# A change to a kernel

A Trainium2 kernel in raw Bass. Each change is traced through the code before it is run; then its result is given, and at the end why.

## The inputs

The reference program's inputs, by name, type and shape:

~~~text
x: float32 [1, 4096, 512]
ctx_1024: float32 [1, 3202, 512]
itok_BxS2_4_31999: int32 [1, 3202]
ctxb_2048x64: float32 [1, 3202, 64]
L0_xattn_A: float32 [64, 64]
L0_xattn_Bmat: float32 [512, 64]
L0_xattn_Cmat: float32 [64, 512]
L0_xattn_W_in: float32 [512, 512]
L0_xattn_b_in: float32 [512]
L0_xattn_W_qkv: float32 [1536, 512]
L0_xattn_b_qkv: float32 [1536]
L0_xattn_W_o: float32 [512, 512]
L0_xattn_b_o: float32 [512]
L0_xattn_W_prog: float32 [512, 64]
L0_xattn_b_prog: float32 [512]
L0_xattn_g1: float32 [512]
L0_xattn_beta1: float32 [512]
L0_xattn_g2: float32 [512]
L0_xattn_beta2: float32 [512]
~~~

## The kernel

This version passes the check below. Parts that the changes do not touch are left out, as marked.

~~~python
from contextlib import ExitStack
import concourse.bass as bass
from concourse import mybir
F32 = mybir.dt.float32
F32R = mybir.dt.float32r
I32 = mybir.dt.int32
ALU = mybir.AluOpType
ACT = mybir.ActivationFunctionType
AX_X = mybir.AxisListType.X
P = 128
T = 4096
KEYS = 3202
NT = -(-KEYS // P)
KPAD = NT * P
H = 512
FC = H // P
NH = 8
HD = H // NH
SD = 64
EPS = 1e-5
SCALE = HD ** -0.5
GT = 2
GW = GT * P
X_G = T // GW
C_G = KPAD // GW
NG = X_G + C_G
QB = 512
QT = QB // P
PAIRS = NH // 2
BLOCKS = T // QB
UNITS = BLOCKS * PAIRS
NJ = NT // 2
PAD_SCORE = -2.0 ** 100
TAIL = 6 * QB
TAIL_N = KEYS - TAIL
NM = 6 * QT + 2
M_BEFORE = [[], [0 + 1], [4], [6], [8], [10], [12], [14], [16], [18], [20], [22], []]
M_MID = [[], [2], [], [], [], [24], [25], [], [], [], [], [], []]
M_AFTER = [[0], [3], [5], [7], [9], [11], [13], [15], [17], [19], [21], [23], []]
M_ORDER = [m for j in range(NJ) for m in M_BEFORE[j] + M_MID[j] + M_AFTER[j]]
V_TILES = [11, 13, 15, 17, 19, 21, 23, 24, 25]
P_TILES = [t for t in range(NT) if t not in V_TILES]
PT_SLOTS = 4
LCH = 16
NCH = T // LCH
TOL2 = 2.0 ** -38
MOD_LO = 96
def wait(eng, sem, value):
    if value > 0:
        eng.wait_ge(sem, value)
def projected(n):
    return 4 * (n + 1) if n < X_G else 4 * X_G + 6 * (n + 1 - X_G)
def added_by(n):
    u, t = divmod(n, NT)
    tiles = V_TILES if t in V_TILES else P_TILES
    return t in V_TILES, len(tiles) * u + tiles.index(t) + 1
def build(nc, x, ctx, ctxb, w_qkv_t, w_o_t, w_in, bmat, w_prog_t, a_t, cmat, cols, bo_rows, b_prog, out):
    es = ExitStack()
    with es:
        base = -(-nc.sbuf_base // 32) * 32
        es.enter_context(nc.sbuf_tensor("arena", [P, 53200], F32))
        def at(name, shape, offset, dt=F32):
            return nc.alloc_sbuf_tensor_at(name, shape, dt, offset=base + 4 * offset)
        def sem(name):
            return es.enter_context(nc.semaphore(name))
        q_scratch = nc.dram_tensor("q_scratch", [BLOCKS, 2, PAIRS, P, QB], F32).ap()
        o_scratch = nc.dram_tensor("o_scratch", [BLOCKS, 2, PAIRS, P, QB], F32).ap()
        VV = PAIRS * 2 * KPAD
        RR = VV + NT * H
        kk = at("kk", [P, PAIRS, 2, KPAD], 0, F32R)
        v = at("v", [P, NT, H], VV)
        w3 = at("w3", [P, 3, FC, H], VV)
        win_sb = at("win_sb", [P, FC, H], VV + 12 * H)
        b_sb = at("b_sb", [P, FC, SD], VV + 16 * H)
        xs = (at("xs0", [P, GT, H], RR + 10240), at("xs1", [P, GT, H], VV + 24 * H))
        wkv = at("wkv", [P, 2, 2, FC, H], RR, F32R)
        n0 = at("n0", [P, 2, FC, GW], RR + 8192, F32R)
        def wq(lo):
            return kk[:, 0, lo, 0:FC * H].rearrange("p (c n) -> p c n", c=FC)
        def q_stage(slot, lo):
            return kk[:, 1 + slot, lo, 0:FC * GW].rearrange("p (c k) -> p c k", c=FC)
        def n_part(slot, lo):
            return kk[:, :, lo, TAIL:KPAD] if slot else n0[:, lo]
        qh = [at("qh0", [P, QB], RR + 11264, F32R)] + [at(f"qh{i}", [P, QB], RR + QB * (i - 1), F32R) for i in (1, 2, 3)]
        ql = [at(f"ql{i}", [P, QB], RR + 1536 + QB * i, F32R) for i in (0, 1)]
        sh = [at(f"sh{i}", [P, QB], RR + 2560 + QB * i, F32R) for i in (0, 1)]
        ost = at("ost", [P, 2, QB], RR + 3584, F32R)
        pt = at("pt", [P, PT_SLOTS, 2 * QB], RR + 4608)
        accv = at("accv", [P, 2 * QB], RR + 8704)
        accp = at("accp", [P, 2 * QB], RR + 9728)
        oraw = at("oraw", [P, QB], RR + 10752)
        mxp = at("mxp", [P, QT, HD + 1], RR + 11776)
        mx_part = at("mx_part", [P, QT, 2, 7], RR + 12040)
        rden = at("rden", [P, QB], RR + 12096)
        ones_row = at("ones_row", [P, P], RR + 12608, F32R)
        ident = at("ident", [P, P], RR + 12736)
        ones = at("ones", [P, HD], RR + 12864)
        w_u = at("w_u", [P, FC, SD], RR + 12928)
        col = at("col", [P, 8, FC], RR + 13184)
        small = at("small", [P, 48], RR + 13216)
        stats = small[:, 0:12].rearrange("p (t s) -> p t s", t=GT)
        mv = small[:, 12:16].rearrange("p (t s) -> p t s", t=GT)
        ve = small[:, 16:18]
        yi = small[:, 18:20].bitcast(I32)
        ya = small[:, 20:24].rearrange("p (s t) -> p s t", s=2)
        yb = small[:, 24:26]
        nmr = small[:, 26:30].rearrange("p (s t) -> p s t", s=2)
# ... lines 108 to 146 left out
        s_to = s_all[:, 1:T + 1].rearrange("p (c k) -> p k c", k=LCH)
        g1, be1, g2, be2, bq, bk, bv_, bin_ = (col[:, i, :] for i in range(8))
        ps = es.enter_context(nc.psum_tensor("ps", [P, 8, 512], F32))
        cols_loaded = sem("cols_loaded"); w_loaded = [sem("wq_loaded"), sem("wk_loaded"), sem("wv_loaded")]
        win_loaded = sem("win_loaded")
        consts = sem("consts"); ones_set = sem("ones_set")
        bias_mm = sem("bias_mm"); bias_ready = sem("bias_ready")
        wu_mm = sem("wu_mm"); wu_raw = sem("wu_raw"); cu_mm = sem("cu_mm"); wu_ready = sem("wu_ready")
        wq_hi = sem("wq_hi"); wq_lo = sem("wq_lo"); w_scaled = sem("w_scaled"); wkv_hi = sem("wkv_hi"); wkv_lo = sem("wkv_lo")
        xs_loaded = [sem("xs_loaded_0"), sem("xs_loaded_1")]
        ln_step = sem("ln_step"); ln_ready = sem("ln_ready"); normed = sem("normed"); turned = sem("turned")
        n_hi = sem("n_hi"); n_ready = sem("n_ready"); proj_done = sem("proj_done")
        q_hi = sem("q_hi"); q_ready = sem("q_ready"); q_stored = [sem("q_stored_0"), sem("q_stored_1")]
        v_ready = sem("v_ready"); k_hi = sem("k_hi"); k_ready = sem("k_ready")
        qh_loaded = [sem(f"qh_loaded_{i}") for i in range(4)]; ql_loaded = [sem(f"ql_loaded_{i}") for i in range(2)]
        max_done = sem("max_done"); max_taken = sem("max_taken"); max_ready = sem("max_ready")
        max_turned = sem("max_turned"); shift_ready = sem("shift_ready")
        scored = sem("scored"); exped = sem("exped"); pv_done = sem("pv_done")
        added_v = sem("added_v"); added_p = sem("added_p"); summed = sem("summed"); sum_spread = sem("sum_spread")
# ... lines 166 to 179 left out
        s_hi = sem("s_hi"); s_lo = sem("s_lo"); f_done = sem("f_done"); f_added = sem("f_added"); stored = sem("stored")
        block = es.enter_context(nc.Block())
        def halves(ap):
            return ap.rearrange("p (c k) -> p c k", c=2)
        def scan_halves():
            return ((h, slice(h * NCH // 2, (h + 1) * NCH // 2)) for h in (0, 1))
        @block.sync
        def _(sp):
            def load_xs(n):
                wait(sp, turned, 2 * (n - 1))
                src = x.rearrange("(g t p) f -> g p t f", p=P, t=GT)[n] if n < X_G \
                    else ctx.rearrange("(g t p) f -> g p t f", p=P, t=GT)[n - X_G]
                sp.dma_start(xs[n % 2][:, :, :], src).then_inc(xs_loaded[n % 2], 16)
            def store_q(n):
                sp.wait_ge(q_ready, FC * (n + 1))
                b, half = n // 2, n % 2
                for lo in (0, 1):
                    sp.dma_start(q_scratch[b, lo].rearrange("c p k -> p c k")[:, :, half * GW:(half + 1) * GW],
                                 q_stage(n % 2, lo).bitcast(F32)).then_inc(q_stored[n % 2], 16)
            def load_qh(w):
                b, p = divmod(w, PAIRS)
                sp.dma_start(qh[w % 4][:, :].bitcast(F32), q_scratch[b, 0, p]).then_inc(qh_loaded[w % 4], 16)
            def load_ql(w):
                b, p = divmod(w, PAIRS)
                sp.dma_start(ql[w % 2][:, :].bitcast(F32), q_scratch[b, 1, p]).then_inc(ql_loaded[w % 2], 16)
            sp.dma_start(col[:, :, :], cols).then_inc(cols_loaded, 16)
            load_xs(0)
            sp.dma_start(w3[:, 0], w_qkv_t[:, 0]).then_inc(w_loaded[0], 16)
            load_xs(1)
            sp.dma_start(b_sb[:, :, :], bmat).then_inc(win_loaded, 16)
            sp.dma_start(win_sb[:, :, :], w_in).then_inc(win_loaded, 16)
            sp.dma_start(w3[:, 1], w_qkv_t[:, 1]).then_inc(w_loaded[1], 16)
            sp.dma_start(w3[:, 2], w_qkv_t[:, 2]).then_inc(w_loaded[2], 16)
            for n in range(2, NG):
                load_xs(n)
                if n - 2 < X_G:
                    store_q(n - 2)
                if n == X_G + 4:
                    for half in (0, 1):
                        sp.wait_ge(q_stored[half], 32 * (X_G // 2))
                    load_qh(0)
            sp.wait_ge(proj_done, projected(NG - 1))
            load_ql(0)
            for w in (1, 2, 3):
                load_qh(w)
            def store_o(u):
                b, p = divmod(u, PAIRS)
                sp.wait_ge(o_lo, u + 1)
                sp.dma_start(o_scratch[b].rearrange("l c p k -> c p l k")[p], ost[:, :, :].bitcast(F32)).then_inc(o_stored, 16)
            def load_og(d):
                for lo in (0, 1):
                    src = o_scratch[d // 2, lo].rearrange("c p k -> p c k")[:, :, (d % 2) * GW:(d % 2 + 1) * GW]
                    sp.dma_start(og[:, d % 2, lo].bitcast(F32), src).then_inc(og_loaded[d % 2], 16)
            def load_x2(d):
                sp.dma_start(xb[:, d % 2], x.rearrange("(g t p) f -> g p t f", p=P, t=GT)[d])\
                    .then_inc(x2_loaded[d % 2], 16)
            for u in range(UNITS):
                wait(sp, scored, NT * u)
                if u + 1 < UNITS:
                    load_ql(u + 1)
# ... lines 240 to 257 left out
            for half in (0, 1):
                sp.dma_start(at_sb[:, half * SD:(half + 1) * SD], a_t).then_inc(mod_loaded, 16)
            store_o(UNITS - 1)
            sp.wait_ge(o_stored, 16 * UNITS)
# ... lines 262 to 272 left out
        def _(pool):
            nc.gpsimd.memset(ident[:, :], 0.0).then_inc(consts, 1)
            pool.wait_ge(consts, 1)
            nc.gpsimd.affine_select(out=ident[:, :], in_=ident[:, :], compare_op=ALU.not_equal, fill=1.0,
                                    base=0, pattern=[[-1, P]], channel_multiplier=1).then_inc(consts, 1)
            nc.gpsimd.memset(ones[:, :], 1.0)
            nc.gpsimd.memset(mxp[:, :, :], 0.0)
            nc.gpsimd.memset(pad[:, :], PAD_SCORE)
            nc.gpsimd.memset(ones_row[:, :].bitcast(F32), 0.0).then_inc(ones_set, 1)
            pool.wait_ge(ones_set, 1)
            nc.gpsimd.memset(pad[0:KEYS - (NT - 1) * P, :], 0.0)
            nc.gpsimd.memset(ones_row[0:1, :].bitcast(F32), 1.0)
            nc.gpsimd.memset(ones_row[HD:HD + 1, :].bitcast(F32), 1.0).then_inc(ones_set, 1)
            pool.wait_ge(ones_set, 2)
            for w in (1, 2):
                pool.wait_ge(bias_mm, w + 1)
                for c in range(FC):
                    nc.gpsimd.tensor_scalar(w3[:, w, c], w3[:, w, c], g1[:, c:c + 1], None, ALU.mult)\
                        .then_inc(w_scaled, 1)
                for c in range(FC):
                    pool.wait_ge(wkv_hi, FC * (w - 1) + (c + 1))
                    nc.gpsimd.tensor_tensor(wkv[:, w - 1, 1, c], w3[:, w, c], wkv[:, w - 1, 0, c].bitcast(F32),
                                            ALU.subtract).then_inc(wkv_lo, 1)
            pool.wait_ge(proj_done, projected(NG - 1))
            for slot in (0, 1):
                ins = nc.gpsimd.memset(sh[slot][:, :].bitcast(F32), 0.0)
            ins.then_inc(ones_set, 1)
            def add_tile(u, t):
                n = NT * u + t
                pool.wait_ge(exped, n + 1)
                if t == P_TILES[0]:
                    wait(pool, summed, u)
                    nc.gpsimd.tensor_copy(accp[:, :], pt[:, n % PT_SLOTS]).then_inc(added_p, 1)
                else:
                    pool.wait_ge(added_p, added_by(n)[1] - 1)
                    nc.gpsimd.tensor_tensor(accp[:, :], accp[:, :], pt[:, n % PT_SLOTS], ALU.add).then_inc(added_p, 1)
            def low_o(u):
                pool.wait_ge(o_hi, u + 1)
                nc.gpsimd.tensor_tensor(ost[:, 1], oraw[:, :], ost[:, 0].bitcast(F32), ALU.subtract).then_inc(o_lo, 1)
            for u in range(UNITS):
                for t in P_TILES:
                    add_tile(u, t)
                    if t == 16 and u > 0:
                        low_o(u - 1)
            low_o(UNITS - 1)
            pool.wait_ge(bo_ready, 1)
            for d in range(X_G):
                pool.wait_ge(x2_loaded[d % 2], 16 * (d // 2 + 1))
                for t in range(GT):
                    ins = nc.gpsimd.tensor_tensor(xb[:, d % 2, t], xb[:, d % 2, t], bo[:, :], ALU.add)
                ins.then_inc(xb_ready, 1)
            for d in range(X_G):
                pool.wait_ge(s_hi, d + 1)
                nc.gpsimd.tensor_tensor(s1[SD:2 * SD, d % 2], s_all[:, d * GW + 1:(d + 1) * GW + 1],
                                        s1[0:SD, d % 2].bitcast(F32), ALU.subtract).then_inc(s_lo, 1)
        @block.scalar
        def _(act):
            def norm(n):
                act.wait_ge(ln_ready, n + 1)
                for t in range(GT):
                    ins = nc.scalar.activation(xs[n % 2][:, t], xs[n % 2][:, t], ACT.Identity,
                                               bias=nmr[:, n % 2, t:t + 1], scale=ya[:, n % 2, t:t + 1])
                ins.then_inc(normed, 1)
            def high_n(n):
                if n > 1:
                    act.wait_ge(proj_done, projected(n - 2))
                for k in (0, 1):
                    act.wait_ge(turned, 2 * n + (k + 1))
                    nc.scalar.activation(n_part(n % 2, 0)[:, 2 * k:2 * k + 2], halves(ps[:, k, :]), ACT.Copy)\
                        .then_inc(n_hi, 1)
            def high_q(n):
                wait(act, q_stored[n % 2], 32 * (n // 2))
                if n == 0:
                    act.wait_ge(bias_ready, 1)
                for c in range(FC):
                    act.wait_ge(proj_done, projected(n - 1) + (c + 1))
                    nc.scalar.activation(q_stage(n % 2, 0)[:, c], ps[:, 2 + c, 0:GW], ACT.Identity,
                                         bias=bqkv[:, 0, c:c + 1]).then_inc(q_hi, 1)
            def take_v(g, t):
                act.wait_ge(proj_done, projected(X_G + g - 1) + (1, 4)[t])
                nc.scalar.activation(v[:, GT * g + t], ps[:, 7, :], ACT.Copy).then_inc(v_ready, 1)
            def high_k(g, c):
                act.wait_ge(proj_done, projected(X_G + g - 1) + (2, 3, 5, 6)[c])
                nc.scalar.activation(kk[:, c, 0, g * GW:(g + 1) * GW], ps[:, 2 + c % 3, 0:GW], ACT.Identity,
                                     bias=bqkv[:, 1, c:c + 1]).then_inc(k_hi, 1)
            act.wait_ge(cols_loaded, 16)
            act.wait_ge(w_loaded[0], 16)
            for c in range(FC):
                nc.scalar.activation(wq(0)[:, c], w3[:, 0, c], ACT.Identity, scale=g1[:, c:c + 1]).then_inc(wq_hi, 1)
            norm(0)
            norm(1)
            high_n(0)
            for n in range(NG):
                if n + 2 < NG:
                    norm(n + 2)
                if n + 1 < NG:
                    high_n(n + 1)
                if n < X_G:
                    high_q(n)
                    if 5 <= n < 13:
                        w, c = divmod(n - 5, FC)
                        act.wait_ge(w_scaled, n - 4)
                        nc.scalar.activation(wkv[:, w, 0, c], w3[:, w + 1, c], ACT.Copy).then_inc(wkv_hi, 1)
                else:
                    g = n - X_G
                    if g == 0:
                        act.wait_ge(bias_ready, 2)
                        act.wait_ge(wkv_lo, 2 * FC)
                    take_v(g, 0)
                    high_k(g, 0)
                    high_k(g, 1)
                    take_v(g, 1)
                    high_k(g, 2)
                    high_k(g, 3)
            def shift(w):
                act.wait_ge(max_turned, w + 1)
                if w == 0:
                    act.wait_ge(ones_set, 3)
                nc.scalar.activation(sh[w % 2][0:HD + 1, :], ps[0:HD + 1, 7, :], ACT.Copy, scale=-1.0)\
                    .then_inc(shift_ready, 1)
            def exp_tile(u, t):
                n = NT * u + t
                act.wait_ge(scored, n + 1)
                if n >= PT_SLOTS:
                    act.wait_ge(pv_done, n - PT_SLOTS + 1)
                    by_v, count = added_by(n - PT_SLOTS)
                    act.wait_ge(added_v if by_v else added_p, count)
                b = 2 * (t % 2)
                src = ps[:, b:b + 2, :].rearrange("p a k -> p (a k)")
# ... lines 402 to 404 left out
                else:
                    nc.scalar.activation(pt[:, n % PT_SLOTS], src, ACT.Exp, scale=SCALE).then_inc(exped, 1)
            def take_o(u):
                act.wait_ge(pv_done, NT * (u + 1))
                wait(act, o_lo, u)
                nc.scalar.activation(oraw[:, :], ps[:, 6, :], ACT.Copy).then_inc(o_taken, 1)
            def high_o(u):
                act.wait_ge(o_scaled, u + 1)
                wait(act, o_stored, 16 * u)
                nc.scalar.activation(ost[:, 0], oraw[:, :], ACT.Copy).then_inc(o_hi, 1)
            shift(0)
# ... lines 416 to 431 left out
            def norm2(d):
                act.wait_ge(ln2_ready, d + 1)
                wait(act, n2_turned, 2 * d)
                for t in range(GT):
                    ins = nc.scalar.activation(xn[:, t], x1[:, GT * d + t], ACT.Identity,
                                               bias=nmr[:, d % 2, t:t + 1], scale=ya[:, d % 2, t:t + 1])
                ins.then_inc(normed2, 1)
            def take_n2(d):
                wait(act, u_done, d - 1)
                for k in (0, 1):
                    act.wait_ge(n2_turned, 2 * d + (k + 1))
                    nc.scalar.activation(nt[:, d % 2, 2 * k:2 * k + 2], halves(ps[:, 4 + k, :]), ACT.Copy)\
                        .then_inc(n2t_ready, 1)
            def take_u(d):
                act.wait_ge(u_done, d + 1)
                nc.scalar.activation(u_all[:, d * GW:(d + 1) * GW], ps[0:SD, 6, 0:GW], ACT.Identity,
                                     bias=cu[:, 0:1]).then_inc(u_ready, 1)
            for d in range(X_G):
                norm2(d)
# ... lines 451 to 471 left out
            for d in range(X_G):
                wait(act, f_done, GT * (d - 1))
                src = s_all[:, d * GW + 1:(d + 1) * GW + 1]
                nc.scalar.activation(s1[0:SD, d % 2], src, ACT.Copy)
                nc.scalar.activation(s2[0:SD, d % 2], src, ACT.Copy).then_inc(s_hi, 1)
        @block.vector
        def _(dve):
            steps = [0]
            def link(ins):
                steps[0] += 1
                ins.then_inc(ln_step, 1)
                dve.wait_ge(ln_step, steps[0])
            def layernorm(slot, src, done):
                for t in range(GT):
                    ins = nc.vector.bn_stats(stats[:, t, :], src(t))
                link(ins)
                for t in range(GT):
                    ins = nc.vector.bn_aggr(mv[:, t, :], stats[:, t, :])
                link(ins)
                link(nc.vector.tensor_scalar(ve[:, :], mv[:, :, 1], EPS, None, ALU.add))
                link(nc.vector.tensor_scalar(yi[:, :], ve[:, :].bitcast(I32), 1, None, ALU.logical_shift_right))
                y = ya[:, slot, :]
                link(nc.vector.tensor_scalar(y.bitcast(I32), yi[:, :], -1, 0x5F3759DF, ALU.mult, ALU.add))
                for _ in range(3):
                    link(nc.vector.tensor_tensor(yb[:, :], y, y, ALU.mult))
                    link(nc.vector.scalar_tensor_tensor(out=yb[:, :], in0=yb[:, :], scalar=-0.5,
                                                        in1=ve[:, :], op0=ALU.mult, op1=ALU.mult))
                    link(nc.vector.scalar_tensor_tensor(out=y, in0=yb[:, :], scalar=1.5,
                                                        in1=y, op0=ALU.add, op1=ALU.mult))
                nc.vector.scalar_tensor_tensor(out=nmr[:, slot, :], in0=mv[:, :, 0], scalar=-1.0, in1=y,
                                               op0=ALU.mult, op1=ALU.mult).then_inc(done, 1)
            def norm_stats(n):
                dve.wait_ge(xs_loaded[n % 2], 16 * (n // 2 + 1))
                wait(dve, normed, n - 1)
                layernorm(n % 2, lambda t: xs[n % 2][:, t], ln_ready)
            def low_n(n):
                for k in (0, 1):
                    dve.wait_ge(n_hi, 2 * n + (k + 1))
                    nc.vector.tensor_tensor(n_part(n % 2, 1)[:, 2 * k:2 * k + 2], halves(ps[:, k, :]),
                                            n_part(n % 2, 0)[:, 2 * k:2 * k + 2].bitcast(F32),
                                            ALU.subtract).then_inc(n_ready, 1)
            def low_q(n):
                for c in range(FC):
                    dve.wait_ge(q_hi, FC * n + (c + 1))
                    nc.vector.scalar_tensor_tensor(out=q_stage(n % 2, 1)[:, c], in0=ps[:, 2 + c, 0:GW],
                                                   scalar=bqkv[:, 0, c:c + 1],
                                                   in1=q_stage(n % 2, 0)[:, c].bitcast(F32),
                                                   op0=ALU.add, op1=ALU.subtract).then_inc(q_ready, 1)
            def low_k(g):
                for c in range(FC):
                    dve.wait_ge(k_hi, FC * g + (c + 1))
                    nc.vector.scalar_tensor_tensor(out=kk[:, c, 1, g * GW:(g + 1) * GW], in0=ps[:, 2 + c % 3, 0:GW],
                                                   scalar=bqkv[:, 1, c:c + 1],
                                                   in1=kk[:, c, 0, g * GW:(g + 1) * GW].bitcast(F32),
                                                   op0=ALU.add, op1=ALU.subtract).then_inc(k_ready, 1)
            def take_max(w, m, i):
                dve.wait_ge(max_done, NM * w + (i + 1))
                src = ps[:, 5:7, :] if w == 0 else ps[:, 4:6, :]
                if m < NM - 2:
                    nc.vector.tensor_reduce(mx_part[:, m % QT, :, m // QT], src, AX_X, ALU.max).then_inc(max_taken, 1)
                else:
                    a = 2 * (m - (NM - 2))
                    nc.vector.tensor_reduce(mx_part[:, a:a + 2, :, 6].rearrange("p q h -> p h q"),
                                            src[:, :, 0:2 * TAIL_N].rearrange("p h (q k) -> p h q k", q=2),
                                            AX_X, ALU.max).then_inc(max_taken, 1)
            def row_max(w):
                dve.wait_ge(max_taken, NM * (w + 1))
                wait(dve, max_turned, w)
                nc.vector.tensor_reduce(mxp[:, :, 0:HD + 1:HD], mx_part[:, :, :, :], AX_X, ALU.max).then_inc(max_ready, 1)
            dve.wait_ge(cols_loaded, 16)
            norm_stats(0)
            for c in range(FC):
                dve.wait_ge(wq_hi, c + 1)
                nc.vector.scalar_tensor_tensor(out=wq(1)[:, c], in0=w3[:, 0, c], scalar=g1[:, c:c + 1],
                                               in1=wq(0)[:, c].bitcast(F32), op0=ALU.mult, op1=ALU.subtract)\
                    .then_inc(wq_lo, 1)
            dve.wait_ge(bias_mm, 1)
            nc.vector.tensor_tensor(bqkv[:, 0], ps[:, 7, 0:FC], bq, ALU.add).then_inc(bias_ready, 1)
            norm_stats(1)
            low_n(0)
            for n in range(NG):
                if n + 2 < NG:
                    norm_stats(n + 2)
                if n + 1 < NG:
                    low_n(n + 1)
                if n < X_G:
                    low_q(n)
                    if n == 2:
                        dve.wait_ge(wu_mm, 1)
                        nc.vector.tensor_copy(w_u[:, :, :].rearrange("p c s -> p (c s)"), ps[:, 6, 0:FC * SD])\
                            .then_inc(wu_raw, 1)
                    if n == 4:
                        dve.wait_ge(cu_mm, 1)
                        nc.vector.tensor_copy(cu[:, :], ps[0:SD, 6, 0:1])
                        nc.vector.tensor_tensor(w_u[:, :, :], w_u[:, :, :],
                                                g2.rearrange("p (c o) -> p c o", o=1).to_broadcast([P, FC, SD]),
                                                ALU.mult).then_inc(wu_ready, 1)
                    if n == 5:
                        dve.wait_ge(bias_mm, 3)
                        nc.vector.tensor_tensor(bqkv[:, 1:3], ps[:, 7, FC:3 * FC].rearrange("p (w c) -> p w c", w=2),
                                                col[:, 5:7, :], ALU.add).then_inc(bias_ready, 1)
                else:
                    g = n - X_G
# ... lines 575 to 582 left out
            def add_tile(u, t):
                n = NT * u + t
                dve.wait_ge(exped, n + 1)
                if t == V_TILES[0]:
                    wait(dve, sum_spread, u)
                    nc.vector.tensor_copy(accv[:, :], pt[:, n % PT_SLOTS]).then_inc(added_v, 1)
                else:
                    dve.wait_ge(added_v, added_by(n)[1] - 1)
                    nc.vector.tensor_tensor(accv[:, :], accv[:, :], pt[:, n % PT_SLOTS], ALU.add).then_inc(added_v, 1)
            def total(u):
                dve.wait_ge(added_v, len(V_TILES) * (u + 1))
                dve.wait_ge(added_p, len(P_TILES) * (u + 1))
                nc.vector.tensor_tensor(accv[:, :], accv[:, :], accp[:, :], ALU.add).then_inc(summed, 1)
            def invert(u, i):
                dve.wait_ge(sum_spread, u + 1)
                c = slice(i * P, (i + 1) * P)
                nc.vector.reciprocal(rden[:, c], ps[:, 7, c]).then_inc(rden_ready, 1)
            def scale_o(u):
                dve.wait_ge(rden_ready, 4 * (u + 1))
                dve.wait_ge(o_taken, u + 1)
                nc.vector.tensor_tensor(oraw[:, :], oraw[:, :], rden[:, :], ALU.mult).then_inc(o_scaled, 1)
            def low_wo():
                dve.wait_ge(wo_hi, FC)
                for c in range(FC):
                    ins = nc.vector.tensor_tensor(wo_hl[:, 1, c], wo_raw[:, c], wo_hl[:, 0, c].bitcast(F32), ALU.subtract)
                ins.then_inc(wo_lo, 1)
            for u in range(UNITS):
                for j in range(NJ):
# ... lines 611 to 631 left out
                    if u == UNITS - 1 and j == NJ - 1:
                        low_wo()
                        dve.wait_ge(bo_mm, 1)
                        dve.wait_ge(bo_loaded, 16)
                        nc.vector.tensor_tensor(bo[:, :], ps[:, 4, :], bo[:, :], ALU.add).then_inc(bo_ready, 1)
            add_tile(UNITS - 1, 25)
            total(UNITS - 1)
# ... lines 639 to 641 left out
            def project(d):
                dve.wait_ge(xb_ready, d + 1)
                for t in range(GT):
                    dve.wait_ge(y_done, GT * d + (t + 1))
                    nc.vector.tensor_tensor(x1[:, GT * d + t, :], ps[:, 2 + t, :], xb[:, d % 2, t], ALU.add)\
                        .then_inc(x1_ready, 1)
                dve.wait_ge(x1_ready, GT * (d + 1))
                wait(dve, normed2, d - 1)
                layernorm(d % 2, lambda t: x1[:, GT * d + t, :], ln2_ready)
            for d in range(X_G):
                project(d)
                if d == 0:
# ... lines 654 to 661 left out
                    dve.wait_ge(mod_mm, 1)
                    nc.vector.tensor_tensor(c_aug[SD:SD + 1, :], ps[0:1, 7, :], bp[:, :], ALU.add).then_inc(mod_ready, 1)
                if d == 2:
                    dve.wait_ge(c_hi, 1)
# ... lines 666 to 671 left out
            for k in range(LCH):
                for h, c in scan_halves():
                    dve.wait_ge(silu_done, 2 * k + (h + 1))
                    nc.vector.tensor_tensor(st[:, 1 - k % 2, c], sg[:, c], u_steps[:, k, c], ALU.add).then_inc(st_ready, 1)
            dve.wait_ge(st_ready, 2 * (LCH + 1))
            nc.vector.tensor_copy(end1, st[:, 0]).then_inc(cmp_step, 1)
# ... lines 678 to 681 left out
            for k in range(LCH):
                for h, c in scan_halves():
                    dve.wait_ge(silu_done, 2 * (LCH + k) + (h + 1))
                    nc.vector.tensor_tensor(s_to[:, k, c], sg[:, c], u_steps[:, k, c], ALU.add).then_inc(st_ready, 1)
            dve.wait_ge(st_ready, 2 * (2 * LCH + 2))
            ends = s_to[:, LCH - 1, :]
            nc.vector.tensor_tensor(diff, ends, end1, ALU.subtract).then_inc(cmp_step, 1)
            dve.wait_ge(cmp_step, 2)
            nc.vector.tensor_tensor(sq[:, 0], diff, diff, ALU.mult)
            nc.vector.tensor_tensor(sq[:, 1], ends, ends, ALU.mult).then_inc(cmp_step, 1)
            dve.wait_ge(sums_done, 1)
            nc.vector.tensor_copy(e_row, ps[0:1, 3, 0:NCH]).then_inc(cmp_step, 1)
            dve.wait_ge(cmp_step, 4)
            nc.vector.scalar_tensor_tensor(out=lhs_row, in0=e_row, scalar=-TOL2, in1=ps[0:1, 2, 0:NCH],
                                           op0=ALU.mult, op1=ALU.add).then_inc(cmp_step, 1)
            dve.wait_ge(cmp_step, 5)
            nc.vector.tensor_scalar(ok_row, lhs_row, 0.0, None, ALU.is_le).then_inc(cmp_step, 1)
            dve.wait_ge(cmp_step, 6)
            nc.vector.tensor_reduce(flag_f[:, 0:1], ok_row, AX_X, ALU.min).then_inc(cmp_step, 1)
# ... lines 701 to 704 left out
            with dve.If(good == 0):
                with dve.Fori(0, T) as n:
                    dve.wait_ge(seq_silu, n + 1)
                    nc.vector.tensor_tensor(s_all[:, bass.ds(n + 1, 1)], sg[:, 0:1], u_all[:, bass.ds(n, 1)],
                                            ALU.add).then_inc(seq_st, 1)
                dve.wait_ge(seq_st, T)
            for d in range(X_G):
                for t in range(GT):
                    dve.wait_ge(f_done, GT * d + (t + 1))
                    nc.vector.tensor_tensor(x1[:, GT * d + t, :], ps[:, 4 + 2 * (d % 2) + t, :],
                                            x1[:, GT * d + t, :], ALU.add).then_inc(f_added, 1)
        @block.tensor
        def _(pe):
            mm = nc.tensor.matmul
            PASSES = [(k, a, b) for k in range(FC) for a, b in ((0, 0), (0, 1), (1, 0))]
            def turn(n):
                pe.wait_ge(normed, n + 1)
                wait(pe, n_ready, 2 * n)
                for c in range(FC):
                    for t in range(GT):
                        ins = nc.tensor.transpose(ps[:, c // 2, (c % 2) * GW + t * P:(c % 2) * GW + (t + 1) * P],
                                                  xs[n % 2][:, t, c * P:(c + 1) * P], ident[:, :])
                    if c % 2:
                        ins.then_inc(turned, 1)
            def bias(w):
                pe.wait_ge(w_loaded[w], 16)
                for m in range(FC):
                    for k in range(FC):
                        ins = mm(ps[:, 7, FC * w + m:FC * w + m + 1], w3[:, w, k, m * P:(m + 1) * P], be1[:, k:k + 1],
                                 start=(k == 0), stop=(k == FC - 1))
                ins.then_inc(bias_mm, 1)
            def project_q(n):
                pe.wait_ge(n_ready, 2 * (n + 1))
                for c in range(FC):
                    wait(pe, q_ready, FC * (n - 1) + (c + 1))
                    for i, (k, a, b) in enumerate(PASSES):
                        ins = mm(ps[:, 2 + c, 0:GW], wq(a)[:, k, c * P:(c + 1) * P], n_part(n % 2, b)[:, k],
                                 start=(i == 0), stop=(i == len(PASSES) - 1))
                    ins.then_inc(proj_done, 1)
            def project_v(n, t):
                g = n - X_G
                wait(pe, v_ready, GT * g + t)
                for i, (k, a, b) in enumerate(PASSES):
                    ins = mm(ps[:, 7, :], n_part(n % 2, a)[:, k, t * P:(t + 1) * P], wkv[:, 1, b, k],
                             start=(i == 0), stop=(i == len(PASSES) - 1))
                ins.then_inc(proj_done, 1)
            def project_k(n, c):
                g = n - X_G
                if g == 0 and c < 3:
                    pe.wait_ge(q_ready, FC * (X_G - 1) + (c + 1))
                wait(pe, k_ready, FC * g + 1 if c == 3 else FC * (g - 1) + (4, 2, 3)[c])
                for i, (k, a, b) in enumerate(PASSES):
                    ins = mm(ps[:, 2 + c % 3, 0:GW], wkv[:, 0, a, k, c * P:(c + 1) * P], n_part(n % 2, b)[:, k],
                             start=(i == 0), stop=(i == len(PASSES) - 1))
                ins.then_inc(proj_done, 1)
            def maxima(w, m, i):
                wait(pe, max_taken, NM * w + i)
                if i == 0:
                    pe.wait_ge(qh_loaded[w % 4], 16 * (w // 4 + 1))
# ... lines 764 to 777 left out
            def turn_max(w):
                pe.wait_ge(max_ready, w + 1)
                wait(pe, rden_ready, 4 * (w - 1))
                for q in range(QT):
                    ins = nc.tensor.transpose(ps[0:HD + 1, 7, q * P:(q + 1) * P], mxp[:, q, :], ident[:, :])
                ins.then_inc(max_turned, 1)
# ... lines 784 to 787 left out
            for n in range(NG):
# ... lines 789 to 812 left out
                else:
# ... lines 814 to 822 left out
                    if g >= 2:
                        wait(pe, k_ready, FC * (2 * ((g - 2) // 2) + 1) + 1)
                        maxima(0, 2 * (g - 2), 2 * (g - 2))
                    project_v(n, 1)
# ... lines 827 to 838 left out
            def scores(u, t):
                n, p = NT * u + t, u % PAIRS
                if t == 0:
                    pe.wait_ge(shift_ready, u + 1)
                    pe.wait_ge(qh_loaded[u % 4], 16 * (u // 4 + 1))
                    pe.wait_ge(ql_loaded[u % 2], 16 * (u // 2 + 1))
                wait(pe, exped, n - 1)
                b, key = 2 * (t % 2), slice(t * P, (t + 1) * P)
                rows = (slice(0, HD), slice(HD, 2 * HD))
# ... lines 848 to 856 left out
            def pv(u, t):
                n, p = NT * u + t, u % PAIRS
                if t == 0:
                    wait(pe, o_taken, u)
                pe.wait_ge(exped, n + 1)
                for h in (0, 1):
                    f = P * p + HD * h
                    ins = mm(ps[HD * h:HD * (h + 1), 6, :], v[:, t, f:f + HD], pt[:, n % PT_SLOTS, h * QB:(h + 1) * QB],
                             start=(t == 0), stop=(t == NT - 1))
                ins.then_inc(pv_done, 1)
            def spread_sum(u):
                pe.wait_ge(summed, u + 1)
                if u + 1 < UNITS:
                    pe.wait_ge(shift_ready, u + 2)
                for h in (0, 1):
                    ins = mm(ps[HD * h:HD * (h + 1), 7, :], ones[:, :], accv[:, h * QB:(h + 1) * QB], start=True, stop=True)
                ins.then_inc(sum_spread, 1)
            def bias_o():
                pe.wait_ge(bvb_ready, 1)
                pe.wait_ge(wo_loaded, 16)
                pe.wait_ge(max_taken, NM * UNITS)
                for k in range(FC):
                    ins = mm(ps[:, 4, :], bvb[:, k, :], wo_raw[:, k, :], start=(k == 0), stop=(k == FC - 1))
                ins.then_inc(bo_mm, 1)
# ... lines 881 to 909 left out
            def project(d, t):
                pe.wait_ge(og_loaded[d % 2], 32 * (d // 2 + 1))
                wait(pe, x1_ready, GT * (d - 1) + (t + 1))
                rows = slice(t * P, (t + 1) * P)
                for i, (k, a, b) in enumerate(PASSES):
                    ins = mm(ps[:, 2 + t, :], og[:, d % 2, a, k, rows], wo_hl[:, b, k],
                             start=(i == 0), stop=(i == len(PASSES) - 1))
                ins.then_inc(y_done, 1)
            def turn2(d):
                pe.wait_ge(normed2, d + 1)
                wait(pe, n2t_ready, 2 * d)
                for c in range(FC):
                    for t in range(GT):
                        ins = nc.tensor.transpose(ps[:, 4 + c // 2, (c % 2) * GW + t * P:(c % 2) * GW + (t + 1) * P],
                                                  xn[:, t, c * P:(c + 1) * P], ident[:, :])
                    if c % 2:
                        ins.then_inc(n2_turned, 1)
            def finish(d):
                pe.wait_ge(n2t_ready, 2 * (d + 1))
                wait(pe, u_ready, d)
                for k in range(FC):
                    ins = mm(ps[0:SD, 6, 0:GW], w_u[:, k, :], nt[:, d % 2, k, :], start=(k == 0), stop=(k == FC - 1))
                ins.then_inc(u_done, 1)
# ... lines 933 to 979 left out
def kernel(**inputs):
# ... lines 981 to 984 left out
    def column(a):
        return a.reshape(FC, P).T
    def padded(a):
        return np.concatenate([a, np.zeros((KPAD - KEYS, a.shape[1]), a.dtype)], axis=0)
# ... lines 989 to 1007 left out
    args = [nc.dram_tensor(k, list(a.shape), mybir.dt.from_np(a.dtype), kind="ExternalInput").ap()
            for k, a in arrays.items()]
    out = nc.dram_tensor("out", [T, H], F32, kind="ExternalOutput").ap()
# ... lines 1011 to 1014 left out
~~~

## The check

Each version is built for the chip and then run in the instruction-level simulator with its race detector on. The run must end, and the outputs must be finite and agree with the reference within bounds. A version can fail by a data race, a semaphore race, a deadlock, NaN or inf, wrong values, a read of memory that it has not written, or a refusal by the build. The simulator fills memory that was never written with NaN and refuses most reads of bytes that still belong to an earlier tile.

## Change 1, to the kernel above

~~~diff
--- before.py
+++ after.py
@@ -24,6 +24,7 @@
 X_G = T // GW
 C_G = KPAD // GW
 NG = X_G + C_G
+X_SLOTS = 8
 QB = 512
 QT = QB // P
 PAIRS = NH // 2
@@ -50,6 +51,12 @@
         eng.wait_ge(sem, value)
 def projected(n):
     return 4 * (n + 1) if n < X_G else 4 * X_G + 6 * (n + 1 - X_G)
+def x_slot(n):
+    return n % X_SLOTS if n < NG - 1 else (NG - 1 - 4) % X_SLOTS
+def x_before(n):
+    return n - X_SLOTS if n < NG - 1 else n - 4
+def x_turn(n):
+    return sum(x_slot(m) == x_slot(n) for m in range(n + 1))
 def added_by(n):
     u, t = divmod(n, NT)
     tiles = V_TILES if t in V_TILES else P_TILES
@@ -72,9 +79,14 @@
         w3 = at("w3", [P, 3, FC, H], VV)
         win_sb = at("win_sb", [P, FC, H], VV + 12 * H)
         b_sb = at("b_sb", [P, FC, SD], VV + 16 * H)
-        xs = (at("xs0", [P, GT, H], RR + 10240), at("xs1", [P, GT, H], VV + 24 * H))
+        x_slots = [at("xs0", [P, GT, H], RR + 10240)] \
+            + [at(f"xs{i}", [P, GT, H], VV + (18 + 2 * i) * H) for i in (1, 2, 3)] \
+            + [at(f"xs{i}", [P, GT, H], (i + 2) * KPAD - 1280) for i in (4, 5)] \
+            + [at(f"xs{i}", [P, GT, H], (i - 2) * KPAD - 1280) for i in (6, 7)]
         wkv = at("wkv", [P, 2, 2, FC, H], RR, F32R)
         n0 = at("n0", [P, 2, FC, GW], RR + 8192, F32R)
+        def xs(n):
+            return x_slots[x_slot(n)]
         def wq(lo):
             return kk[:, 0, lo, 0:FC * H].rearrange("p (c n) -> p c n", c=FC)
         def q_stage(slot, lo):
@@ -91,6 +103,14 @@
         oraw = at("oraw", [P, QB], RR + 10752)
         mxp = at("mxp", [P, QT, HD + 1], RR + 11776)
         mx_part = at("mx_part", [P, QT, 2, 7], RR + 12040)
+        lnb = at("lnb", [P, 64], RR + 12096)
+        stats1 = lnb[:, 0:24].rearrange("p (t s) -> p t s", t=2 * GT)
+        mv1 = lnb[:, 24:32].rearrange("p (t s) -> p t s", t=2 * GT)
+        ve1 = lnb[:, 32:36]
+        yi1 = lnb[:, 36:40].bitcast(I32)
+        yb1 = lnb[:, 40:44]
+        ya1 = lnb[:, 44:52].rearrange("p (s t) -> p s t", s=2)
+        nmr1 = lnb[:, 52:60].rearrange("p (s t) -> p s t", s=2)
         rden = at("rden", [P, QB], RR + 12096)
         ones_row = at("ones_row", [P, P], RR + 12608, F32R)
         ident = at("ident", [P, P], RR + 12736)
@@ -153,7 +173,7 @@
         bias_mm = sem("bias_mm"); bias_ready = sem("bias_ready")
         wu_mm = sem("wu_mm"); wu_raw = sem("wu_raw"); cu_mm = sem("cu_mm"); wu_ready = sem("wu_ready")
         wq_hi = sem("wq_hi"); wq_lo = sem("wq_lo"); w_scaled = sem("w_scaled"); wkv_hi = sem("wkv_hi"); wkv_lo = sem("wkv_lo")
-        xs_loaded = [sem("xs_loaded_0"), sem("xs_loaded_1")]
+        xs_loaded = [sem(f"xs_loaded_{i}") for i in range(X_SLOTS)]
         ln_step = sem("ln_step"); ln_ready = sem("ln_ready"); normed = sem("normed"); turned = sem("turned")
         n_hi = sem("n_hi"); n_ready = sem("n_ready"); proj_done = sem("proj_done")
         q_hi = sem("q_hi"); q_ready = sem("q_ready"); q_stored = [sem("q_stored_0"), sem("q_stored_1")]
@@ -186,10 +206,10 @@
         @block.sync
         def _(sp):
             def load_xs(n):
-                wait(sp, turned, 2 * (n - 1))
+                wait(sp, turned, 2 * (x_before(n) + 1))
                 src = x.rearrange("(g t p) f -> g p t f", p=P, t=GT)[n] if n < X_G \
                     else ctx.rearrange("(g t p) f -> g p t f", p=P, t=GT)[n - X_G]
-                sp.dma_start(xs[n % 2][:, :, :], src).then_inc(xs_loaded[n % 2], 16)
+                sp.dma_start(xs(n)[:, :, :], src).then_inc(xs_loaded[x_slot(n)], 16)
             def store_q(n):
                 sp.wait_ge(q_ready, FC * (n + 1))
                 b, half = n // 2, n % 2
@@ -205,16 +225,21 @@
             sp.dma_start(col[:, :, :], cols).then_inc(cols_loaded, 16)
             load_xs(0)
             sp.dma_start(w3[:, 0], w_qkv_t[:, 0]).then_inc(w_loaded[0], 16)
-            load_xs(1)
+            for n in (1, 2, 3):
+                load_xs(n)
             sp.dma_start(b_sb[:, :, :], bmat).then_inc(win_loaded, 16)
             sp.dma_start(win_sb[:, :, :], w_in).then_inc(win_loaded, 16)
+            for n in (4, 5):
+                load_xs(n)
             sp.dma_start(w3[:, 1], w_qkv_t[:, 1]).then_inc(w_loaded[1], 16)
             sp.dma_start(w3[:, 2], w_qkv_t[:, 2]).then_inc(w_loaded[2], 16)
-            for n in range(2, NG):
+            for n in (6, 7):
                 load_xs(n)
-                if n - 2 < X_G:
-                    store_q(n - 2)
-                if n == X_G + 4:
+            for n in range(X_SLOTS, NG):
+                load_xs(n)
+                if 0 <= n - X_SLOTS - 1 < X_G:
+                    store_q(n - X_SLOTS - 1)
+                if n == X_SLOTS + X_G + 1:
                     for half in (0, 1):
                         sp.wait_ge(q_stored[half], 32 * (X_G // 2))
                     load_qh(0)
@@ -330,8 +355,9 @@
             def norm(n):
                 act.wait_ge(ln_ready, n + 1)
                 for t in range(GT):
-                    ins = nc.scalar.activation(xs[n % 2][:, t], xs[n % 2][:, t], ACT.Identity,
-                                               bias=nmr[:, n % 2, t:t + 1], scale=ya[:, n % 2, t:t + 1])
+                    ins = nc.scalar.activation(xs(n)[:, t], xs(n)[:, t], ACT.Identity,
+                                               bias=nmr1[:, n // 2 % 2, n % 2 * GT + t:n % 2 * GT + t + 1],
+                                               scale=ya1[:, n // 2 % 2, n % 2 * GT + t:n % 2 * GT + t + 1])
                 ins.then_inc(normed, 1)
             def high_n(n):
                 if n > 1:
@@ -355,18 +381,18 @@
                 act.wait_ge(proj_done, projected(X_G + g - 1) + (2, 3, 5, 6)[c])
                 nc.scalar.activation(kk[:, c, 0, g * GW:(g + 1) * GW], ps[:, 2 + c % 3, 0:GW], ACT.Identity,
                                      bias=bqkv[:, 1, c:c + 1]).then_inc(k_hi, 1)
+            norm(0)
             act.wait_ge(cols_loaded, 16)
             act.wait_ge(w_loaded[0], 16)
             for c in range(FC):
                 nc.scalar.activation(wq(0)[:, c], w3[:, 0, c], ACT.Identity, scale=g1[:, c:c + 1]).then_inc(wq_hi, 1)
-            norm(0)
+            high_n(0)
             norm(1)
-            high_n(0)
             for n in range(NG):
+                if n + 1 < NG:
+                    high_n(n + 1)
                 if n + 2 < NG:
                     norm(n + 2)
-                if n + 1 < NG:
-                    high_n(n + 1)
                 if n < X_G:
                     high_q(n)
                     if 5 <= n < 13:
@@ -481,6 +507,34 @@
                 steps[0] += 1
                 ins.then_inc(ln_step, 1)
                 dve.wait_ge(ln_step, steps[0])
+            def inverse_root(mv_, ve_, yi_, yb_, y, mean_rows, out, done, count):
+                link(nc.vector.tensor_scalar(ve_, mv_, EPS, None, ALU.add))
+                link(nc.vector.tensor_scalar(yi_, ve_.bitcast(I32), 1, None, ALU.logical_shift_right))
+                link(nc.vector.tensor_scalar(y.bitcast(I32), yi_, -1, 0x5F3759DF, ALU.mult, ALU.add))
+                for _ in range(3):
+                    link(nc.vector.tensor_tensor(yb_, y, y, ALU.mult))
+                    link(nc.vector.scalar_tensor_tensor(out=yb_, in0=yb_, scalar=-0.5,
+                                                        in1=ve_, op0=ALU.mult, op1=ALU.mult))
+                    link(nc.vector.scalar_tensor_tensor(out=y, in0=yb_, scalar=1.5,
+                                                        in1=y, op0=ALU.add, op1=ALU.mult))
+                nc.vector.scalar_tensor_tensor(out=out, in0=mean_rows, scalar=-1.0, in1=y,
+                                               op0=ALU.mult, op1=ALU.mult).then_inc(done, count)
+            def norm_stats(n, last):
+                a = n % 2 * GT
+                dve.wait_ge(xs_loaded[x_slot(n)], 16 * x_turn(n))
+                for t in range(GT):
+                    ins = nc.vector.bn_stats(stats1[:, a + t, :], xs(n)[:, t])
+                if last:
+                    link(ins)
+            def norm_scale(first, last):
+                a, b = first % 2 * GT, last % 2 * GT + GT
+                wait(dve, normed, first // 2 * 2 - 2)
+                for t in range(a, b):
+                    ins = nc.vector.bn_aggr(mv1[:, t, :], stats1[:, t, :])
+                link(ins)
+                slot = first // 2 % 2
+                inverse_root(mv1[:, a:b, 1], ve1[:, a:b], yi1[:, a:b], yb1[:, a:b], ya1[:, slot, a:b],
+                             mv1[:, a:b, 0], nmr1[:, slot, a:b], ln_ready, last + 1 - first)
             def layernorm(slot, src, done):
                 for t in range(GT):
                     ins = nc.vector.bn_stats(stats[:, t, :], src(t))
@@ -488,22 +542,8 @@
                 for t in range(GT):
                     ins = nc.vector.bn_aggr(mv[:, t, :], stats[:, t, :])
                 link(ins)
-                link(nc.vector.tensor_scalar(ve[:, :], mv[:, :, 1], EPS, None, ALU.add))
-                link(nc.vector.tensor_scalar(yi[:, :], ve[:, :].bitcast(I32), 1, None, ALU.logical_shift_right))
-                y = ya[:, slot, :]
-                link(nc.vector.tensor_scalar(y.bitcast(I32), yi[:, :], -1, 0x5F3759DF, ALU.mult, ALU.add))
-                for _ in range(3):
-                    link(nc.vector.tensor_tensor(yb[:, :], y, y, ALU.mult))
-                    link(nc.vector.scalar_tensor_tensor(out=yb[:, :], in0=yb[:, :], scalar=-0.5,
-                                                        in1=ve[:, :], op0=ALU.mult, op1=ALU.mult))
-                    link(nc.vector.scalar_tensor_tensor(out=y, in0=yb[:, :], scalar=1.5,
-                                                        in1=y, op0=ALU.add, op1=ALU.mult))
-                nc.vector.scalar_tensor_tensor(out=nmr[:, slot, :], in0=mv[:, :, 0], scalar=-1.0, in1=y,
-                                               op0=ALU.mult, op1=ALU.mult).then_inc(done, 1)
-            def norm_stats(n):
-                dve.wait_ge(xs_loaded[n % 2], 16 * (n // 2 + 1))
-                wait(dve, normed, n - 1)
-                layernorm(n % 2, lambda t: xs[n % 2][:, t], ln_ready)
+                inverse_root(mv[:, :, 1], ve[:, :], yi[:, :], yb[:, :], ya[:, slot, :],
+                             mv[:, :, 0], nmr[:, slot, :], done, 1)
             def low_n(n):
                 for k in (0, 1):
                     dve.wait_ge(n_hi, 2 * n + (k + 1))
@@ -539,7 +579,8 @@
                 wait(dve, max_turned, w)
                 nc.vector.tensor_reduce(mxp[:, :, 0:HD + 1:HD], mx_part[:, :, :, :], AX_X, ALU.max).then_inc(max_ready, 1)
             dve.wait_ge(cols_loaded, 16)
-            norm_stats(0)
+            norm_stats(0, True)
+            norm_scale(0, 0)
             for c in range(FC):
                 dve.wait_ge(wq_hi, c + 1)
                 nc.vector.scalar_tensor_tensor(out=wq(1)[:, c], in0=w3[:, 0, c], scalar=g1[:, c:c + 1],
@@ -547,13 +588,21 @@
                     .then_inc(wq_lo, 1)
             dve.wait_ge(bias_mm, 1)
             nc.vector.tensor_tensor(bqkv[:, 0], ps[:, 7, 0:FC], bq, ALU.add).then_inc(bias_ready, 1)
-            norm_stats(1)
             low_n(0)
+            norm_stats(1, True)
+            norm_scale(1, 1)
+            norm_stats(2, False)
+            norm_stats(3, True)
+            norm_scale(2, 3)
             for n in range(NG):
-                if n + 2 < NG:
-                    norm_stats(n + 2)
                 if n + 1 < NG:
                     low_n(n + 1)
+                if n % 2 == 0:
+                    for i in (n + 4, n + 5):
+                        if i < NG:
+                            norm_stats(i, i == n + 5 or i == NG - 1)
+                elif n + 3 < NG:
+                    norm_scale(n + 3, min(n + 4, NG - 1))
                 if n < X_G:
                     low_q(n)
                     if n == 2:
@@ -723,7 +772,7 @@
                 for c in range(FC):
                     for t in range(GT):
                         ins = nc.tensor.transpose(ps[:, c // 2, (c % 2) * GW + t * P:(c % 2) * GW + (t + 1) * P],
-                                                  xs[n % 2][:, t, c * P:(c + 1) * P], ident[:, :])
+                                                  xs(n)[:, t, c * P:(c + 1) * P], ident[:, :])
                     if c % 2:
                         ins.then_inc(turned, 1)
             def bias(w):
~~~

### Trace

1. The diff in order.
- Helpers: `X_SLOTS = 8`, `x_slot`, `x_before`, `x_turn`.
- Layout: `xs` grows from two to eight SBUF buffers, and a new `lnb` lies on `rden`'s first 64 floats.
- Semaphores: `xs_loaded` grows from 2 to 8.
- SP: loads 0 to 7 are issued up front, `store_q` lags by nine groups, and `load_qh(0)` moves to n == 25.
- ACT: `norm` reads `ya1`/`nmr1`; norm(0) moves ahead of the weights; `high_n` now precedes `norm`.
- DVE: statistics are computed in pairs, `inverse_root` is shared, and `ln_ready` rises by `count`.
- PE: `turn` reads `xs(n)`.

2. Constants. T/GW gives X_G = 16. NT = 26, KPAD = 3328, C_G = 13, NG = 29. VV = 26624, RR = 39936, and RR + 13216 + 48 = 53200 fills the arena exactly. The arena does not grow.

3. Slot addresses, 1024 floats each. xs0 is RR+10240..11264, after `n0` (RR+8192..10240) and before `qh0` (RR+11264). xs1, xs2 and xs3 are VV+20H..22H, 22H..24H and 24H..26H. `b_sb` ends at VV+16H+256. xs4 is 6*KPAD-1280, i.e. row (c=2, lo=1) of `kk`, columns 2048..3072. xs5 is row (3,0), xs6 row (1,1), xs7 row (2,0), same columns. `wq` uses row 0 columns 0..2048, `q_stage` columns 0..1024 of pairs 1 and 2, `n_part(1)` columns 3072..3328. Apart from the K and V writes of steps 4 and 5, no printed buffer of the projection phase overlaps. Lines 108 to 146 are left out, so buffers named only there cannot be compared.

4. Does a K write reach xs4..xs7 too soon? `high_k` writes columns 2048..3072 for g = 8..11, n = 24..27. Slots 4..7 are last used by n = 20..23, because `x_slot(28)` is 24 % 8 = 0, not 4. `high_k(8, 0)` waits for a projection of group 24, which waits `n_ready` 50. That needs `high_n(24)`, which waits `turned` 49 and 50. All turns up to 23 have then finished. `low_k` follows `k_hi`. Ordered.

5. Does a V write reach xs1..xs3 too soon? Tiles 20 and 21 are written at g = 10 (n = 26), and slot 1 ends with n = 25. Tiles 22 and 23 come at n = 27, slot 2 ending with 26. Tiles 24 and 25 come at n = 28, slot 3 ending with 27. `take_v` waits on `proj_done` of its own group, hence on that group's turn, hence on the previous one.

6. Reuse by DMA. Loads 0..7 compute waits of at most 2*(7-8+1) = 0. Load 8 waits `turned` 2, that is turn(0). Load 20 waits 26, which covers turn(12). Load 28 has `x_before` 24 and waits 50, turn(24). Each turn follows `normed`, and `normed` follows the statistics through `ln_ready`, so all readers of the slot are done.

7. `xs_loaded` counts: n = 8 waits 32 on slot 0; n = 20 waits 48 on slot 4; n = 28 counts 0, 8, 16, 24, 28 and waits 80. Two transfers sharing one semaphore in flight could fill each other's count, as the Trainium skill warns under "DMA: Bandwidth & Descriptors". Here the next load of a slot is issued only after its earlier wait has led to a turn, so only one is in flight.

8. Can delayed stores hang ACT? In `range(8, 29)`, n = 9..24 issue `store_q(0..15)`. `high_q(m)` needs store m-2. Store m-2 stands after load m+7, which waits turn(m-1). That turn needs norm(m-1), at ACT iteration m-3, and `low_n(m-2)`, at DVE iteration m-3. Both precede `high_q(m)`. For m = 2: store 0 follows load 9, which waits turn(1); norm(1) is in the prologue. No cycle.

9. `load_qh(0)`: at n = 25 the wait of 32*8 = 256 on both semaphores follows stores up to 15, issued at n = 24. Load 25 waits turn(17). The first printed `maxima(0, ...)` is at g = 2, n = 18, so PE needs `qh_loaded` only after turn(17). The old position waited turn(18), which is stricter. The body of `maxima` is partly left out; its printed wait is satisfied by this chain.

10. DVE coverage. The prologue handles 0, 1 and the pair (2,3). Iteration 0 takes statistics 4 and 5; iteration 1 scales (4,5). Iteration 12 takes 16 and 17; iteration 13 scales them. Iteration 24 takes 28 alone with last=True, since `i == NG - 1`; iteration 25 scales `(28, min(29, 28))`. `ln_ready` totals 1, 2, 4, 6, ..., 28, 29. `norm(2)` waits 3 and passes at 4, when both statistics are ready.

11. Are the halves of `lnb` reused early? Slot is `first // 2 % 2`. Scale (4,5) writes slot 0 after `normed` 2; (6,7) writes slot 1 after 4; (28,28) writes slot 0 after 26, covering 24 and 25. `stats1[0:2]` is rewritten by group 4 after the linked aggregates of (2,3). The unlinked first statistics of a pair are followed on DVE by the linked ones. ACT and DVE are strict FIFO queues per the Trainium skill's "TensorE: Matmul & The Clock Gate", but FIFO alone does not make a read after write safe. The protection is `link(ins)` on the pair's last statistics, with `dve.wait_ge` before `bn_aggr`. Each later dependent step is linked as well.

12. Does `lnb` meet `rden`? Fields end at float 60 of 64, `mx_part` ends exactly at RR+12096. `invert` writes `rden` after `sum_spread`, long after norm(28) fed turn(28) and the projections. That closes the alias.

13. Progress between ACT and DVE. Prologue: norm(0) needs scale(0,0); `wq_hi` feeds `wq_lo`; `high_n(0)` needs turn(0); DVE `low_n(0)` follows; then scale(1,1) releases norm(1). turn(1) already waits `n_ready` 2, so it never precedes `low_n(0)`. PE prologue lines 784 to 787 are left out, but the `bias_mm` 1 that DVE needs before `low_n(0)` was needed before it in the old order too. Middle: ACT iteration 2 runs `high_n(3)`, then norm(4), needing DVE iteration 1, whose `low_n(2)` needs `high_n(2)` at ACT iteration 1. Last: norm(28) at ACT iteration 26 needs DVE iteration 25; statistics 28 at iteration 24 need turn(24), already implied by `low_n(25)`. No wait points forward.

14. Moving `norm(0)` before `cols_loaded`: it reads only `xs`, `ya1`, `nmr1`, written before `ln_ready` 1. Nothing from `col` is touched.

15. Legality. `lnb` slices are 24, 8, 4, 4, 4, 8 and 8 floats, matching their views. Scale and bias remain [P,1] fp32. One new item is `then_inc(done, 2)` on a vector instruction. The Trainium skill's overview lists compute semaphores as rising by 1, so this is the one form of doubtful standing; no printed line shows a refusal, and the count itself matches the waits. Six added semaphores leave the printed total below the 256 on the core, of which some are reserved.

16. PSUM: turn(n+1) still waits `n_ready`, `high_q` and `low_q` keep their banks and waits. `layernorm` for the later phase passes the same operands and count 1, so its arithmetic is unchanged.

17. Weighing. No fault was reached. The riskiest new accesses are the x loads placed inside `kk`, closed by the `turned` waits and by `x_slot(28)` returning slot 0. Remaining doubt lies in the increment of 2 and in unseen overlays of lines 108 to 146. The forecast is that the version passes.

Verdict before the run: it passes the check (chance of passing: 85 in 100).

### Result

The version failed with a data race.

~~~text
RaceCondition: Single-core race (core 0)
WRITE(kk_49) without proper synchronization with prior op READ(kk_49) that updates q_stored_0 to 240, but this WRITE only waited on q_stored_0 >= 224. The prior op is SDMA packets on HWDGE queue of SP (qSPDynamicHW) engines 0,1,2,3,4,5,6,7,8,9,10,11,12,13,14,15 (#58 on engine 0).
Prior Instruction I-203 :  SP DMACopy wait:S[q_ready]>=60 out=[dt.float32@q_scratch_set+3670016:[[512, 128], [65536, 4], [1, 256]]] in=[dt.float32@kk_49_set+6656:[[26624, 128], [256, 4], [1, 256]]] queue=qSPDynamicHW mode=Copy oob_is_err=True cce_op=AluOpType.bypass single_packet=False ant_dge_precooked=True  update:S[q_stored_0]+=16
Current Instruction I-2641 : ACT Activation wait:S[proj_done]>=67 out=[dt.float32r@kk_49_set+6656:[[26624, 128], [1, 256]]] in=[dt.float32@ps_set+1536:[[4096, 128], [1, 256]], dt.float32@small_86_set+37:[[48, 128], [1, 1]], 1, 0] func=ActivationFunctionType.Identity  update:S[k_hi]++1
~~~

## Trying a fix

The message's prior READ is the first half of `store_q(14)`: `q_ready` 60, block 7, raising `q_stored_0` to 240. The WRITE is `high_k(0, 1)`, `proj_done` 67, at row (1,0) of `kk`, which is `q_stage(0, 0)`. ACT had waited only 224, in `high_q(14)`. Before the change, stores 14 and 15 preceded load 18 on SP's rings, where a later write follows an earlier read; `norm(18)`, before `high_k(0, ...)`, supplied the order. With `store_q(n - X_SLOTS - 1)` they follow loads 23 and 24, so `norm(18)` proves nothing. ACT needs both stores complete, 256 on each semaphore, before its first K write. One wait at g == 0 also covers `high_k(0, 2)` against store 15 and, through `k_hi`, `low_k`; the delayed stores stay.

~~~diff
--- before.py
+++ after.py
@@ -405,4 +405,6 @@
                         act.wait_ge(bias_ready, 2)
                         act.wait_ge(wkv_lo, 2 * FC)
+                        for half in (0, 1):
+                            act.wait_ge(q_stored[half], 32 * (X_G // 2))
                     take_v(g, 0)
                     high_k(g, 0)
~~~

Each semaphore reaches 256 only after eight stores of two transfers, so the reads of both stages finish before any K write. The new risk is a cycle: store 15 follows load 24, which needs turn(16), and needs `q_ready` 64 from `low_q(15)`. ACT passed `high_n(17)` and `high_q(15)` before waiting, so both can arrive. Later accesses, which this fault may have hidden, and unseen overlays remain the main doubt; a pass is likely. Chance of passing: 86 in 100.

The patched version passed the check.

The run confirms that the missing store wait was the fault that stopped the check; a chip was not tried. The patch cures it with more order than needed. "before its first K write" is too strict: `high_k(0, 0)` writes row (0,0), outside both stages, so `high_k(0, 1)` is the first that needs a wait. Given up is the overlap of `take_v(0, 0)` and `high_k(0, 0)` with the last stores, and of `high_k(0, 1)` and `take_v(0, 1)` with store 15, which reads the other stage.

## Why change 1 failed

The deciding rule is the Trainium skill's, under "DMA: Bandwidth & Descriptors": an engine's semaphore write lands after all its earlier writes. All these transfers use 16 engines, so the old x load's full count also covered the stores. After the change `high_k(0, 1)` depends, in the printed lines, on no x load later than 22. A chip could be harmed: K values could reach `q_scratch` (not run).

The trace in hindsight. Step 4 asked "Does a K write reach xs4..xs7 too soon?" and tested K writes only against the new x slots. Step 3 had already placed `q_stage` in columns 0..1024 of pairs 1 and 2. Step 8 examined the later stores, "Can delayed stores hang ACT?", for progress only, and never asked which later write needs the stage to have been read; its own `store_q` positions at n = 9..24 were enough to raise the question. Step 9 saw the wait for 256, but it is on SP, after load 25, and does not hold back ACT's `high_k(0, 1)`. Step 17 then put the main risk in the x loads inside `kk`, and left the later stores out of its remaining doubts.

Step 15's doubt about the increment of 2 did not matter to this check: the patched version keeps it.

To carry over. When a change moves DMA stores later past loads on the same queue, list every later writer of the store's source and find the wait that covers the last store. Check whether that cover was only a following load's completion.
